# GNN kernel prologue: load waits split per input, scratch re-homed out of the edge buffer, weight folding moved earlier, start gate of the edge phase removed

A Trainium2 kernel in raw Bass, reviewed for correctness before it was run.

## The reference

~~~python
import numpy as np
import jax
import jax.numpy as jnp
def _softmax(x, axis=-1):
    return jax.nn.softmax(x, axis=axis)
def _gelu(x):
    return jax.nn.gelu(x, approximate=True)
def _silu(x):
    return jax.nn.silu(x)
def _sigmoid(x):
    return jax.nn.sigmoid(x)
def _layernorm(x, axis=-1, eps=1e-05):
    m = jnp.mean(x, axis=axis, keepdims=True)
    v = jnp.var(x, axis=axis, keepdims=True)
    return (x - m) / jnp.sqrt(v + eps)
def _scatter_add(tgt, idx, src, axis=0):
    return tgt.at[idx].add(src)
def _segment_sum(src, seg, n):
    return jax.ops.segment_sum(src, seg, n)
kernel_name = 'mk_gnn_resnorm_d2_gnn_r8_81a827'
def setup_inputs(seed: int=0):
    np.random.seed(seed)
    _w = jnp.asarray
    def _rec_inputs():
        import jax
        import jax.numpy as jnp
        _gk = jax.random.key(seed)
        x = -0.000202 + 1 * jax.random.normal(jax.random.fold_in(_gk, 1), (6250, 128), jnp.float32)
        src = jax.random.randint(jax.random.fold_in(_gk, 2), (100000,), 0, 6250, jnp.int32)
        dst = jax.random.randint(jax.random.fold_in(_gk, 3), (100000,), 0, 6250, jnp.int32)
        _o = jnp.argsort(dst, stable=True)
        src = src[_o]
        dst = dst[_o]
        edge_attr_128 = -8.62073e-06 + 0.999901 * jax.random.normal(jax.random.fold_in(_gk, 12), (100000, 128), jnp.float32)
        edge_type_100 = jax.random.randint(jax.random.fold_in(_gk, 14), (100000,), 0, 100, jnp.int32)
        return (x, src, dst, edge_attr_128, edge_type_100)
    x, src, dst, edge_attr_128, edge_type_100 = _rec_inputs()
    def _L0_gnn_setup():
        import jax, jax.numpy as jnp
        import numpy as np
        N_NODES, N_EDGES = (6250, 31250)
        IN_FEAT, OUT_FEAT, NUM_RELS, NUM_HEADS = (128, 128, 100, 4)
        key = jax.random.key(seed)
        ks = jax.random.split(key, 7)
        h = jax.random.normal(ks[0], (N_NODES, OUT_FEAT), dtype=jnp.float32)
        e = jax.random.normal(ks[1], (N_EDGES, IN_FEAT), dtype=jnp.float32)
        fc_w = jax.random.normal(ks[2], (NUM_HEADS * OUT_FEAT, IN_FEAT), dtype=jnp.float32) * 0.05
        attn = jax.random.normal(ks[3], (NUM_RELS, NUM_HEADS, OUT_FEAT), dtype=jnp.float32) * 0.05
        rel = jax.random.randint(ks[4], (N_EDGES,), 0, NUM_RELS, dtype=jnp.int64)
        src = jax.random.randint(ks[5], (N_EDGES,), 0, N_NODES, dtype=jnp.int64)
        dst = jax.random.randint(ks[6], (N_EDGES,), 0, N_NODES, dtype=jnp.int64)
        return {'h': h, 'e': e, 'fc_w': fc_w, 'attn': attn, 'rel': rel, 'src': src, 'dst': dst}
    _L0_gnn_all = _L0_gnn_setup()
    _L0_gnn_in = {k: v for k, v in _L0_gnn_all.items() if k in ('fc_w', 'attn')}
    del _L0_gnn_all
    def _L1_gnn_setup():
        import jax, jax.numpy as jnp
        import numpy as np
        N_NODES = 6250
        N_EDGES = 200000
        D = 128
        NEG_SLOPE = 0.01
        key = jax.random.key(seed)
        ks = jax.random.split(key, 8)
        features = jax.random.normal(ks[0], (N_NODES, D), dtype=jnp.float32)
        edge_index = jax.random.randint(ks[1], (2, N_EDGES), 0, N_NODES, dtype=jnp.int64)
        W = jax.random.normal(ks[2], (D, D), dtype=jnp.float32) * (1.0 / np.sqrt(D))
        b = jax.random.normal(ks[3], (D,), dtype=jnp.float32) * 0.01
        a1_w = jax.random.normal(ks[4], (D,), dtype=jnp.float32) * (1.0 / np.sqrt(D))
        a1_b = jax.random.normal(ks[5], (1,), dtype=jnp.float32) * 0.01
        a2_w = jax.random.normal(ks[6], (D,), dtype=jnp.float32) * (1.0 / np.sqrt(D))
        a2_b = jax.random.normal(ks[7], (1,), dtype=jnp.float32) * 0.01
        return {'features': features, 'edge_index': edge_index, 'W': W, 'b': b, 'a1_w': a1_w, 'a1_b': a1_b, 'a2_w': a2_w, 'a2_b': a2_b}
    _L1_gnn_all = _L1_gnn_setup()
    _L1_gnn_in = {k: v for k, v in _L1_gnn_all.items() if k in ('W', 'b', 'a1_w', 'a1_b', 'a2_w', 'a2_b')}
    del _L1_gnn_all
    return {'x': x, 'src': src, 'dst': dst, 'edge_attr_128': edge_attr_128, 'edge_type_100': edge_type_100, 'L0_gnn_fc_w': _L0_gnn_in['fc_w'], 'L0_gnn_attn': _L0_gnn_in['attn'], 'L1_gnn_W': _L1_gnn_in['W'], 'L1_gnn_b': _L1_gnn_in['b'], 'L1_gnn_a1_w': _L1_gnn_in['a1_w'], 'L1_gnn_a1_b': _L1_gnn_in['a1_b'], 'L1_gnn_a2_w': _L1_gnn_in['a2_w'], 'L1_gnn_a2_b': _L1_gnn_in['a2_b']}
def reference(x, src, dst, edge_attr_128, edge_type_100, L0_gnn_fc_w, L0_gnn_attn, L1_gnn_W, L1_gnn_b, L1_gnn_a1_w, L1_gnn_a1_b, L1_gnn_a2_w, L1_gnn_a2_b):
    import jax
    import jax.numpy as jnp
    def _L0_gnn_ref(h, e, fc_w, attn, rel, src, dst):
        import jax, jax.numpy as jnp
        import numpy as np
        N_NODES, N_EDGES = (6250, 31250)
        IN_FEAT, OUT_FEAT, NUM_RELS, NUM_HEADS = (128, 128, 100, 4)
        num_heads, out_feat = (attn.shape[1], attn.shape[2])
        f = (e @ fc_w.T).reshape(-1, num_heads, out_feat)
        w = attn[rel]
        feat = jnp.sum(jax.nn.leaky_relu(w * f, negative_slope=0.2), axis=1)
        msg = h[src] + feat
        return jax.ops.segment_sum(msg, dst, num_segments=h.shape[0])
    def _L1_gnn_ref(features, edge_index, W, b, a1_w, a1_b, a2_w, a2_b):
        import jax, jax.numpy as jnp
        import numpy as np
        N_NODES = 6250
        N_EDGES = 200000
        D = 128
        NEG_SLOPE = 0.01
        n = features.shape[0]
        h = features @ W.T + b
        s1 = h @ a1_w + a1_b[0]
        s2 = h @ a2_w + a2_b[0]
        src = edge_index[0]
        dst = edge_index[1]
        e = s1[src] + s2[dst]
        e = jnp.where(e >= 0, e, NEG_SLOPE * e)
        m = jax.ops.segment_max(e, src, num_segments=n)
        ex = jnp.exp(e - m[src])
        denom = jax.ops.segment_sum(ex, src, num_segments=n)
        att = ex / denom[src]
        out = jax.ops.segment_sum(att[:, None] * h[dst], src, num_segments=n)
        return out
    edge_index = jnp.stack([src, dst])
    x = _layernorm(x + _L0_gnn_ref(x, edge_attr_128, L0_gnn_fc_w, L0_gnn_attn, edge_type_100, src, dst), axis=-1)
    x = _layernorm(x + _L1_gnn_ref(x, edge_index, L1_gnn_W, L1_gnn_b, L1_gnn_a1_w, L1_gnn_a1_b, L1_gnn_a2_w, L1_gnn_a2_b), axis=-1)
    return x
_drawn_inputs = setup_inputs
def setup_inputs(seed=0):
    import zlib
    import numpy as np
    out = dict(_drawn_inputs(seed))
    spreads = {}
    factors = {'L1_gnn_b': 5.977}
    for name, (base, spread) in spreads.items():
        noise = np.random.default_rng([zlib.crc32(name.encode()), seed]).standard_normal(out[name].shape)
        drawn = base * np.exp(spread * noise) if base else spread * noise
        out[name] = jnp.asarray(drawn.astype(out[name].dtype))
    for name, factor in factors.items():
        out[name] = (out[name] * factor).astype(out[name].dtype)
    return out
~~~

## The kernel before

This version passed the check below.

Parts that the change does not touch are left out, as marked.

~~~python
from contextlib import ExitStack
import concourse.bass as bass
from concourse import mybir
ALU = mybir.AluOpType
ACT = mybir.ActivationFunctionType
AX = mybir.AxisListType
F32 = mybir.dt.float32
BF16 = mybir.dt.bfloat16
I32 = mybir.dt.int32
U16 = mybir.dt.uint16
F16 = mybir.dt.float16
P = 128
N = 6250
E = 100000
NP = P * -(-N // P)
BN = 122
BMUL, BSHIFT = 2149, 18
NS = -(-N // BN)
NX = NS * BN
NLAST = N - (NS - 1) * BN
PMAIN = 112
CHUNKS = [(q, min(q + 8, NS)) for q in range(0, NS, 8)]
HC = 4
HCHUNKS = NS // HC
TG = 4
GE = TG * P
G0 = 4 * -(-E // (4 * GE))
EP = G0 * GE
T0 = G0 * TG
HALF = T0 // 2
# ... lines 31 to 33 left out
W = 64
NREL, NH = 100, 4
D4 = NH * P
SLOTS = 4
S1 = 8
LAG = 5
AHEAD = 5
D1 = 4
HROW = P + 2
HX = P + 3
OROW = P + 1
BIG = 1.0e30
SLOPE0, SLOPE1, EPS = 0.2, 0.01, 1e-5
J = 32
PARTS3 = 3
RSLOTS = 4
RLAG = 3
CH = -(-T1 // P)
TS = CH * P * P
TRASH = 2 * TS
MAX_PASSES = max(-(-NP // W), GE // J)
PASS_IN = 16 * TG * G0 // SLOTS
PASS_SC = 16 * G0 // SLOTS
PAIR_BITS = 10
def build(nc, x, x_t, e, src_pg, dst_pg, dst_g, rel_g, fcT, attn, WT, Wn, b, a1, a1b, a2, a2b, out):
    with ExitStack() as ctx:
        def sb(name, shape, dt=F32):
            return ctx.enter_context(nc.sbuf_tensor(name, shape, dt))
        def sem(name):
            return ctx.enter_context(nc.semaphore(name))
        def sems(name, n):
            return [sem(f"{name}{i}") for i in range(n)]
        base_dram = nc.dram_tensor("base_dram", (2, G0), I32).ap()
        table = nc.dram_tensor("sorted_edges", (TRASH + NS * J, 1), F32).ap()
        h_dram = nc.dram_tensor("h_rows", (NX, HROW), F32).ap()
        loc_dram = nc.dram_tensor("sorted_sources", (TS // GE, GE), BF16).ap()
# ... lines 70 to 162 left out
        top_old = sb("top_old", [P, 2])
        dm = sb("dm", [P, SLOTS])
        decay = sb("decay", [P, SLOTS])
        el = sb("el", [P, 2, TG])
# ... lines 167 to 170 left out
        tmp = accT[:, :].bitcast(I32)
        dst_win = tmp[0:G0 // 2, 0:2 * GE].rearrange("p (j k) -> p j k", j=2)
        bk_i, t_a, t_b, pos_i = [tmp[:, 2 * GE + j * T0:2 * GE + (j + 1) * T0] for j in range(4)]
        cc, cum = [accT[0:NS, 2 * GE + j * T0:2 * GE + (j + 1) * T0] for j in (4, 5)]
        w_flat = w_sb[:, :, :, :].rearrange("p a b k -> p (a b k)")
        tab = w_flat[:, 0:2 * CH * P].rearrange("p (s k) -> p s k", s=2)
        tab_sum = e_sb[:, :, :, :].rearrange("p s u k -> p (s u k)")[:, 0:CH * P]
        src_i, dst_i = [w_flat[:, j * T0:(j + 1) * T0].bitcast(I32) for j in range(2)]
        mT = accT[:, 0:SLOTS * GE // 2].bitcast(BF16).rearrange("p (s k) -> p s k", s=SLOTS)
        pen = accT[:, S1 * GE // 2:S1 * GE // 2 + SLOTS * GE].rearrange("p (s k) -> p s k", s=SLOTS)
        hg_all = room[:, 0:S1 * TG * HROW].rearrange("p (s u k) -> p s u k", s=S1, u=TG)
        hg = [hg_all[:, k, :, :] for k in range(S1)]
# ... lines 183 to 186 left out
        loc_i = y_high[:, 0:CH * P].bitcast(I32)
        loc_b = hs[:, :, :].rearrange("p a k -> p (a k)")[:, GE:GE + CH * P // 2].bitcast(BF16)
        loc_row = z[:, 1, :, :].rearrange("p a k -> p (a k)").bitcast(BF16).rearrange("p (s k) -> p s k", s=RSLOTS)
        at_f, at_r = z_flat[0:NREL, 0:D4], z_flat[0:NREL, D4:2 * D4]
        pos = [y_flat[:, 0:T0], z_flat[:, 0:T0]]
        hs_flat = hs[:, :, :].rearrange("p a k -> p (a k)")
        spots = [f.rearrange("p (u k) -> p u k", u=TG)
                 for f in (z_flat[:, 0:GE], z_flat[:, GE:2 * GE], w_flat[:, GE:2 * GE], hs_flat[:, GE:2 * GE])]
        junk = hs[:, :, :].rearrange("p a k -> p (a k)")[:, 0:GE]
        sd = y_flat[:, 0:CH * P].bitcast(I32)
        ssf = y_high[:, 0:CH * P]
        s1_rest = accT[:, 0:G1]
        both = z_flat[:, 0:CH * P].bitcast(I32)
        msg_flat = msg[:, :, :, :].rearrange("p s u k -> p (s u k)")
        blk_f, live = [msg_flat[:, j * G1:(j + 1) * G1] for j in range(2)]
        ge = msg_flat[0:NS, 2 * G1:3 * G1]
        s1_parts = msg_flat[:, TG * HROW:TG * HROW + 2 * G1].bitcast(BF16)[:, 0:G1 * PARTS3].rearrange(
            "p (g c) -> p g c", c=PARTS3)
        before = accT[0:NS, 2 * GE:2 * GE + T0]
        before_v = before.rearrange("b (g u) -> b g u", u=TG)
        cum_v = cum.rearrange("b (g u) -> b g u", u=TG)
        bk_b = e_sb[:, 0, :, :].rearrange("p u k -> p (u k)").bitcast(BF16)[:, 0:T0]
        off = e_sb[:, 1, :, :].rearrange("p u k -> p (u k)").bitcast(F16)[:, 0:T0]
        pair_b = z[:, 1, :, :].rearrange("p a k -> p (a k)").bitcast(BF16)[:, 0:T0]
        in_pair = [y_high.bitcast(BF16)[:, j * T0:(j + 1) * T0] for j in range(2)]
        low_f, high_f = z_flat[:, 0:T0], y_high[:, 0:T0]
        low_i, high_i, pair_i = low_f.bitcast(I32), high_f.bitcast(I32), y_flat[:, 0:T0].bitcast(I32)
        one_row = xg[0:NS, :, :, :].rearrange("p s u k -> p (s u k)")[:, 0:T0]
        FP = [ctx.enter_context(nc.psum_tensor(f"FP{i}", [P, 2, 512], F32)) for i in range(2)]
        WP = [ctx.enter_context(nc.psum_tensor(f"WP{i}", [P, 512], F32)) for i in range(2)]
        def turned(q):
            return FP[q // HC % 2][0:BN, 0, q % HC * P:(q % HC + 1) * P]
        def h_raw(q):
            bank = (FP[q // HC % 2][0:BN, 1, :], WP[q // HC % 2][0:BN, :])[q % HC // 2]
            return bank[:, q % 2 * HX:(q % 2 + 1) * HX]
        EPS_T = ctx.enter_context(nc.psum_tensor("EP", [P, 512], F32))
        AP_ = ctx.enter_context(nc.psum_tensor("AP", [P, 512], F32))
        def rows_of(k):
            return FP[k % 2][:, 0, :]
        def back_of(k):
            return (EPS_T[:, 0:2 * TG * PARTS3], FP[0][:, 1, 0:2 * TG * PARTS3])[k % 2]
        def sums_of(k):
            return (AP_[:, 0:OROW], FP[1][:, 1, 0:OROW])[k % 2]
        s_load = sem("s_load")
        xt_in = sem("xt_in")
        acc_free = sem("acc_free")
        acc_zero = sem("acc_zero")
        s_wcen = sem("s_wcen")
        s_wcc = sem("s_wcc")
        o_zero = sem("o_zero")
        s_iota = sem("s_iota")
        dve_step = sem("dve_step")
        s_const = sem("s_const")
        s_basew = sem("s_basew")
        s_basef = sem("s_basef")
        s_baser = sem("s_baser")
        s_fillm = sem("s_fillm")
# ... lines 244 to 250 left out
        s_blk = sem("s_blk")
        s_rank = sem("s_rank")
        s_wa = sem("s_wa")
        s_wac = sem("s_wac")
        n_rs = sem("n_rs")
        fin_act = sem("fin_act")
        fin_dve = sem("fin_dve")
        s_picked = sem("s_picked")
        s_member = sem("s_member")
        s_pk = sem("s_pk")
        e_in = sems("e_in", SLOTS)
        rel_in = sems("rel_in", 2)
        xg_in = sems("xg_in", SLOTS)
        sc_in = sems("sc_in", SLOTS)
        s_long = sem("s_long")
        s_longd = sem("s_longd")
        s_bconst = sem("s_bconst")
        boh_ready = sem("boh_ready")
        joh_ready = sem("joh_ready")
# ... lines 270 to 338 left out
        decay_ready = sem("decay_ready")
        ed_ready = sem("ed_ready")
        pr_ready = sem("pr_ready")
        sm_read = sem("sm_read")
        spots_ready = sem("spots_ready")
        h_scaled = sem("h_scaled")
        step_done = sem("step_done")
        st_ready = sem("st_ready")
        s_out = sem("s_out")
        NLOADS = 14
        def pass_count(eng):
            eng.wait_ge(s_passes, 1)
            return eng.value_load(passes[0:1, 0:1], min_val=1, max_val=MAX_PASSES)
        def group_count(eng):
            eng.wait_ge(s_count, 1)
            return eng.value_load(more_groups[0:1, 0:1], min_val=0, max_val=G1 - G1_LEAST)
        def meet(eng, p):
            eng.sem_inc(pass_end, 1)
            eng.wait_ge(pass_go, p + 1)
            eng.sem_inc(meet_turn, 1)
        block = ctx.enter_context(nc.Block())
        @block.sync
        def _(sp):
            sp.dma_start(src_i[:, :], src_pg).then_inc(s_load, 16)
            sp.dma_start(dst_win[:, :, :], dst_g.rearrange("(p j k) -> p j k", j=2, k=GE)).then_inc(s_load, 16)
            sp.dma_start(dst_i[:, :], dst_pg).then_inc(s_load, 16)
            sp.dma_start(fc_sb[:, :], fcT).then_inc(s_load, 16)
            sp.dma_start(at_f[:, :], attn).then_inc(s_load, 16)
            sp.dma_start(wt_sb[:, 0:P], WT).then_inc(s_load, 16)
            sp.dma_start(w_out[:, :], Wn).then_inc(s_load, 16)
            for rep, row in ((b_rep[:, 0:P], b), (a_rep[:, 0, :], a2), (a_rep[:, 1, :], a1)):
                sp.dma_start(rep, row.rearrange("(o k) -> o k", o=1).to_broadcast([P, P])).then_inc(s_load, 16)
            for j, (col, bias) in enumerate(((a2, a2b), (a1, a1b))):
                sp.dma_start(a_col[:, j:j + 1], col.rearrange("(k o) -> k o", o=1)).then_inc(s_load, 16)
                sp.dma_start(ab_rep[:, j:j + 1],
                             bias.rearrange("(o k) -> o k", o=1).to_broadcast([P, 1])).then_inc(s_load, 16)
            sp.wait_ge(s_basef, 1)
            sp.dma_start(base_dram.rearrange("c (p j) -> p c j", j=2), bas_f[:, :, :]).then_inc(s_basew, 16)
            sp.wait_ge(s_basew, 16)
            sp.dma_start(win_rep[:, :, :].rearrange("p c g -> p (c g)"),
                         base_dram.rearrange("(o c) g -> o (c g)", o=1).to_broadcast([P, 2 * G0])
                         ).then_inc(s_baser, 16)
            sp.wait_ge(s_fillm, 1)
            sp.dma_start(table[0:TRASH, :].rearrange("(c p r) k -> p c (r k)", p=P, r=D4),
                         zero.rearrange("p (o r) -> p o r", o=1).to_broadcast([P, TRASH // (P * D4), D4])
                         ).then_inc(s_filled, 16)
            sp.wait_ge(acc_free, 1)
            sp.dma_start(accT[:, 0:N], x_t).then_inc(xt_in, 16)
            sp.wait_ge(s_pk, 1)
            def group(g, k, lead):
                if not lead:
                    sp.wait_ge(f_done, 2 * (g - SLOTS + 1))
                sp.dma_start(e_sb[:, k % SLOTS, :, :],
                             e[bass.ds(g * P, P), :].rearrange("p (u k) -> p u k", u=TG)).then_inc(e_in[k % SLOTS], 16)
                if k >= 2 or not lead:
                    sp.wait_ge(rel_absd, g - 1)
                sp.dma_start(rel_sb[:, k % 2, :],
                             rel_g[bass.ds(g, 1), :].to_broadcast([NREL, GE])).then_inc(rel_in[k % 2], 16)
            with sp.Fori(0, pass_count(sp)) as p:
                for k in range(SLOTS):
# ... lines 399 to 401 left out
                for k in range(SLOTS):
                    sp.wait_ge(sc_in[k], PASS_SC * (p + 1))
                    sp.sem_inc(sp_turn, 1)
                sp.wait_ge(pass_end, 4)
                for signal in (*pass_sems, pass_end):
                    sp.sem_clear(signal)
                sp.sem_inc(pass_go, 1)
            for side_of in range(2):
                sp.dma_start(tab[:, side_of, :].rearrange("p (c r) -> p c r", r=P),
                             table[side_of * TS:(side_of + 1) * TS, :].rearrange("(c p r) k -> p c (r k)", p=P, r=P)
                             ).then_inc(s_srt, 16)
            def sources(g, k, lead):
                if not lead:
                    sp.wait_ge(mT_ready, g - RSLOTS + 1)
                sp.dma_start(loc_row[:, k % RSLOTS, :],
                             loc_dram[bass.ds(g, 1), :].to_broadcast([P, GE])).then_inc(loc_in[k % RSLOTS], 16)
            for c in range(HCHUNKS):
                sp.wait_ge(n_hb, HC * (c + 1))
# ... lines 420 to 445 left out
        def _(pool):
# ... lines 447 to 457 left out
            def scatter(g, k, lead):
# ... lines 459 to 461 left out
                elif not lead:
                    pool.wait_ge(sc_in[SLOTS - 1], PASS_SC * p + g * 4)
                pool.sem_inc(pool_turn, 1)
                pool.indirect_dma_start(table[:, :], bass.IndirectOffsetOnAxis(ap=ridx[:, k:k + 1], axis=0),
                                        runs[:, k, :], None).then_inc(sc_in[k], 16)
# ... lines 467 to 486 left out
            def group1(g, k, lead):
                pool.wait_ge(i1_ready, g + 1)
                if not lead:
                    pool.wait_ge(step_done, g - S1 + 5)
                pool.sem_inc(pool_turn, 1)
                for u in range(TG):
                    pool.indirect_dma_start(hg[k][:, u, :], None, h_dram[:, :], bass.IndirectOffsetOnAxis(
# ... lines 494 to 502 left out
            for q0, q1 in CHUNKS:
                full = min(q1, NS - 1)
                pool.wait_ge(fin_act, q1 // 2)
                pool.wait_ge(fin_dve, q1 // 2)
                pool.dma_start(out[q0 * BN:full * BN, :].rearrange("(b p) k -> p b k", p=BN)[PMAIN:BN, :, :],
                               xn[PMAIN:BN, q0:full, :]).then_inc(out_small, 16)
            pool.wait_ge(out_small, 16 * len(CHUNKS))
        @block.scalar
        def _(act):
            act.wait_ge(s_const, 2)
            act.wait_ge(s_pk, 1)
            def numbers(g, k, lead):
                if not lead:
                    act.wait_ge(xg_in[k], PASS_IN * p + 16 * TG + (g - k - SLOTS) * 16)
                nc.scalar.activation(pks[:, k, :], pk[:, bass.ds(g, 1), :].rearrange("p o k -> p (o k)"),
                                     ACT.Copy).then_inc(pk_ready, 1)
            def relation(g, k, lead):
                act.wait_ge(rel_in[k % 2], 16 + (g - k % 2) * 8)
                if not (lead and k == 0):
                    act.wait_ge(rel_ready, g)
# ... lines 523 to 529 left out
            def copy(g, k, lead, u):
                act.wait_ge(w_done, TG * g + u + 1)
                if u % 2 == 0 and not (lead and 2 * k + u // 2 < 2):
                    act.wait_ge(z_done, 2 * g + u // 2 - 1)
                nc.scalar.activation(w_sb[:, u // 2, u % 2, :], WP[u % 2][:, :], ACT.Copy).then_inc(w_copied, 1)
            def blocks(g, k, lead):
                if k >= 2 or not lead:
                    act.wait_ge(r_done, g - 1)
                for u in range(TG):
                    ins = nc.scalar.activation(boh[:, k % 2, u, :],
                                               onehot[:, :, bass.ds(g * TG + u, 1)].rearrange("p b o -> p (b o)"),
                                               ACT.Identity, bias=0.0, scale=pay[:, bass.ds(g * TG + u, 1)])
# ... lines 542 to 604 left out
            def decays(g, k, lead):
                act.wait_ge(m_ready, g + 1)
                if k >= SLOTS or not lead:
                    act.wait_ge(st_ready, g - 3)
                nc.scalar.activation(decay[:, k % SLOTS:k % SLOTS + 1], dm[:, k % SLOTS:k % SLOTS + 1], ACT.Exp).then_inc(decay_ready, 1)
            def probs(g, k, lead):
                act.wait_ge(ed_ready, g + 1)
# ... lines 612 to 667 left out
        def _(pe):
            for q in range(NS):
                pe.wait_ge(s_oh, q + 1)
                for hf in range(2):
                    mm = pe.matmul(WP[hf][0:NS, 0:HALF], sel[:, NS - 1 - q:2 * NS - 1 - q],
                                   onehot[:, q, hf * HALF:(hf + 1) * HALF], start=(q == 0), stop=(q == NS - 1))
            mm.then_inc(s_cnt, 1)
            pe.wait_ge(s_pad, 1)
            pe.matmul(EPS_T[0:NS, 0:1], tri[0:NS, 0:NS], pad_f[:, :], start=True, stop=True).then_inc(s_bb, 1)
            pe.wait_ge(s_long, 1)
            pe.matmul(AP_[:, 0:NS], ones[0:NS, :], long_diag[:, :], start=True, stop=True).then_inc(s_longd, 1)
            pe.wait_ge(s_ge, 1)
            pe.wait_ge(s_passes, 1)
            pe.matmul(AP_[:, 0:G1], ones[0:NS, :], ge[:, :], start=True, stop=True).then_inc(s_bb, 1)
            pe.wait_ge(s_tb, 1)
            for m in range(NS // 2):
                if m >= 2:
                    pe.wait_ge(s_picked, m - 1)
                for hf in range(2):
                    part = slice(hf * HALF, (hf + 1) * HALF)
                    pe.matmul(FP[m % 2][:, hf, 0:HALF], tri_b[:, :], onehot[:, 2 * m, part], start=True, stop=False)
                    pe.matmul(FP[m % 2][:, hf, 0:HALF], tri_high[:, :], onehot[:, 2 * m + 1, part], start=False,
                              stop=False)
                    mm = pe.matmul(FP[m % 2][:, hf, 0:HALF], pair_col[:, m:m + 1].to_broadcast([P, P]), off[:, part],
                                   start=False, stop=True)
                mm.then_inc(s_rank, 1)
            pe.matmul(WP[0][:, 0:2], w_out[:, :], a_col[:, :], start=True, stop=True).then_inc(s_wa, 1)
            pe.wait_ge(s_wac, 1)
            pe.matmul(WP[1][:, 0:HX], cen[:, :], wt_sb[:, :], start=True, stop=True).then_inc(s_wcen, 1)
            pe.wait_ge(s_wcc, 1)
            pe.wait_ge(s_const, 2)
            def products(g, k, lead, u):
                pair = 2 * g + u // 2
                if u == 0:
                    pe.wait_ge(e_in[k], 16 + (g - k) * 4)
                if u % 2 == 0 and not (lead and 2 * k + u // 2 < 2):
                    pe.wait_ge(z_done, pair - 1)
                mm = pe.matmul(FP[u // 2][:, u % 2, :], e_sb[:, k, u, :], fc_sb[:, :],
                               start=True, stop=True)
                if u % 2 == 1:
# ... lines 708 to 712 left out
                for j in range(3):
                    mm = pe.matmul(WP[u % 2][:, :], rel_oh[:, k % 2, u * P:(u + 1) * P], at_p[:, j, :],
                                   start=(j == 0), stop=(j == 2))
                mm.then_inc(w_done, 1)
            def aggregate(g, k, lead):
# ... lines 718 to 721 left out
                for u in range(TG):
                    mm = pe.matmul(AP_[:, 0:W], msg[:, k % 2, u, :], doh[:, k % 2, u, :], start=(u == 0),
                                   stop=(u == TG - 1))
                mm.then_inc(agg_done, 1)
            def compact(g, k, lead):
# ... lines 727 to 730 left out
                for u in range(TG):
                    mm = pe.matmul(EPS_T[0:NS, 0:J], boh[:, k % 2, u, :], joh[:, k % 2, u, :],
                                   start=(u == 0), stop=(u == TG - 1))
                mm.then_inc(r_done, 1)
# ... lines 735 to 771 left out
            pe.wait_ge(t_cast, 1)
            pe.transpose(EPS_T[0:NS, 0:BN], h_sb[:, :, HX - 1], ident[0:BN, 0:BN]).then_inc(n_s1t, 1)
            pe.wait_ge(n_s1c, 1)
            pe.matmul(AP_[:, 0:G1], s1t[:, :], bg[:, :], start=True, stop=True).then_inc(n_s1g, 1)
# ... lines 776 to 825 left out
        def _(dve):
# ... lines 827 to 835 left out
            v.memset(one_row[:, :], 1.0)
            v.memset(off[:, :], 0.0)
            v.memset(neg_big[:, :], -BIG)
            v.memset(eps_col[:, :], EPS)
# ... lines 840 to 850 left out
            v.tensor_scalar(ident[:, :], iota_row[:, :], iota_col[:, 0:1], None, ALU.is_equal)
            v.tensor_scalar(cen[:, :], iota_row[:, :], iota_col[:, 0:1], None, ALU.is_equal)
            v.tensor_scalar(ident_b[:, :], iota_row[:, :], iota_col[:, 0:1], None, ALU.is_equal)
            v.tensor_scalar(tri[:, :], iota_row[:, :], iota_col[:, 0:1], None, ALU.is_gt)
            link(v.tensor_scalar(tri_b[:, :], iota_row[:, :], iota_col[:, 0:1], None, ALU.is_gt))
            v.tensor_scalar(cen[:, :], cen[:, :], 1.0 / P, None, ALU.subtract)
            cols = ident_b[:, 0:NS].rearrange("p (m c) -> p m c", c=2)
            v.tensor_scalar(tri_high[:, :], tri_b[:, :], float(1 << PAIR_BITS), None, ALU.mult)
            v.scalar_tensor_tensor(pair_col[:, :], cols[:, :, 1], float(1 << PAIR_BITS), cols[:, :, 0], ALU.mult,
                                   ALU.add)
            dve.wait_ge(s_load, 16 * NLOADS)
            v.tensor_reduce(bas_f[:, 1, :], dst_win[:, :, :], AX.X, ALU.max)
            link(v.tensor_reduce(bas_f[:, 0, :], dst_win[:, :, :], AX.X, ALU.min))
            v.tensor_tensor(bas_f[:, 1, :], bas_f[:, 1, :], bas_f[:, 0, :], ALU.subtract).then_inc(s_basef, 1)
            link(v.tensor_scalar(bk_i[:, :], src_i[:, :], BMUL, None, ALU.mult))
            link(v.tensor_scalar(bk_i[:, :], bk_i[:, :], BSHIFT, None, ALU.arith_shift_right))
            link(v.tensor_copy(bk_b[:, :], bk_i[:, :]))
            for q in range(NS):
                v.tensor_scalar(onehot[:, q, :], bk_b[:, :], float(q), None, ALU.is_equal).then_inc(s_oh, 1)
            link(v.tensor_copy(at_p[:, 0, :], at_f[:, :]))
            link(v.tensor_tensor(at_r[:, :], at_f[:, :], at_p[:, 0, :], ALU.subtract))
            link(v.tensor_copy(at_p[:, 1, :], at_r[:, :]))
            link(v.tensor_tensor(at_f[:, :], at_r[:, :], at_p[:, 1, :], ALU.subtract))
            v.tensor_copy(at_p[:, 2, :], at_f[:, :]).then_inc(s_const, 1)
            dve.wait_ge(s_const, 2)
            link(v.memset(pos[1], 0.0))
            link(v.tensor_scalar(pos_i[:, :], bk_i[:, :], 1, None, ALU.bitwise_and))
            link(v.tensor_copy(odd_b[:, :], pos_i[:, :]))
            link(v.tensor_scalar(pos_i[:, :], bk_i[:, :], 1, None, ALU.arith_shift_right))
            v.tensor_copy(pair_b, pos_i[:, :])
            v.tensor_scalar(pk[:, :, :].rearrange("p g u -> p (g u)"), src_i[:, :], N - 1, None, ALU.min)
            v.scalar_tensor_tensor(t_b[:, :], bk_i[:, :], float(BN), src_i[:, :], ALU.mult, ALU.subtract)
            link(v.tensor_scalar(t_a[:, :], dst_i[:, :], 256, P - 1, ALU.mult, ALU.add))
            v.tensor_tensor(pay[:, :], t_a[:, :], t_b[:, :], ALU.add)
            dve.wait_ge(s_baser, 16)
            v.tensor_tensor(dloc[:, :].rearrange("p (g u) -> p g u", u=TG),
                            dst_i[:, :].rearrange("p (g u) -> p g u", u=TG),
                            base_rep.rearrange("p (g o) -> p g o", o=1).to_broadcast([P, G0, TG]), ALU.subtract)
            link(v.tensor_reduce(passes[:, :], span_rep, AX.X, ALU.max))
            link(v.tensor_scalar(passes[:, :], passes[:, :], W, None, ALU.add))
            link(v.tensor_scalar(passes[:, :], passes[:, :], W.bit_length() - 1, None, ALU.arith_shift_right))
            dve.wait_ge(s_cnt, 1)
            for hf in range(2):
                link(v.tensor_copy(cc[:, hf * HALF:(hf + 1) * HALF], WP[hf][0:NS, 0:HALF]))
            link(v.tensor_tensor_scan(cum[:, :], one_row[:, :], cc[:, :], 0.0, ALU.mult, ALU.add))
            link(v.tensor_scalar(tot_i[:, :], cum[:, T0 - 1:T0], 1.0, float(GE - 1), ALU.max, ALU.add))
            link(v.tensor_scalar(tot_i[:, :], tot_i[:, :], 9, 9, ALU.arith_shift_right, ALU.logical_shift_left))
            v.tensor_copy(pad_f[:, :], tot_i[:, :]).then_inc(s_pad, 1)
            link(v.tensor_tensor(before, cum[:, :], cc[:, :], ALU.subtract))
            v.tensor_tensor(off[0:NS, :].rearrange("b (g u) -> b g u", u=TG), before_v,
                            before_v[:, :, 0:1].to_broadcast([NS, G0, TG]), ALU.subtract).then_inc(s_tb, 1)
            link(v.tensor_tensor(left[:, :], cum_v[:, :, TG - 1], before_v[:, :, 0], ALU.subtract))
            link(v.tensor_reduce(longest[:, :], left[:, :], AX.X, ALU.max))
            v.tensor_scalar(long_diag[:, :], ident[0:NS, 0:NS], longest[:, 0:1], None, ALU.mult).then_inc(s_long, 1)
            dve.wait_ge(s_bb, 1)
# ... lines 906 to 908 left out
            dve.wait_ge(s_longd, 1)
            link(v.tensor_reduce(long_all[:, :], AP_[:, 0:NS], AX.X, ALU.max))
            link(v.tensor_scalar(run_passes[:, :], long_all[:, :], float(J - 1), None, ALU.add))
            link(v.tensor_scalar(run_passes[:, :], run_passes[:, :], J.bit_length() - 1, None, ALU.arith_shift_right))
            link(v.tensor_tensor(passes[:, :], passes[:, :], run_passes[:, :], ALU.max))
            v.tensor_scalar(shift[:, :], passes[:, :], float(J), float(J), ALU.mult, ALU.subtract).then_inc(s_passes, 1)
            dve.wait_ge(s_passes, 1)
            link(v.scalar_tensor_tensor(first[:, :], first[:, :], shift[0:NS, 0:1], trash[:, :], ALU.add, ALU.subtract))
            v.tensor_scalar(spot[:, :], before_v[:, :, 0], first[:, 0:1], None, ALU.add)
            link(v.tensor_scalar(left[:, :], left[:, :], shift[0:NS, 0:1], None, ALU.subtract))
            link(v.scalar_tensor_tensor(spot_m[:, :], left[:, :], 0.0, spot[:, :], ALU.is_gt, ALU.mult))
            dve.sem_inc(acc_free, 1)
            v.memset(accT[:, N:], 0.0).then_inc(acc_zero, 1)
            v.tensor_scalar(spot_i[:, :], spot_m[:, :], trash[:, 0:1], None, ALU.add)
            link(v.tensor_scalar(ge[:, :], iota_i[0:NS, 0:G1], float(GE), None, ALU.mult))
            v.tensor_scalar(ge[:, :], ge[:, :], end_f[:, 0:1], None, ALU.is_ge).then_inc(s_ge, 1)
            dve.wait_ge(s_bb, 2)
            link(v.tensor_copy(blk_f[:, :], AP_[:, 0:G1]))
            v.tensor_scalar(bg[:, :], blk_f[0:NS, :], iota_col[0:NS, 0:1], None, ALU.is_equal)
            link(v.memset(start_b[:, 0:1], 1.0))
            link(v.tensor_tensor(start_b[:, 1:G1], blk_f[:, 1:G1], blk_f[:, 0:G1 - 1], ALU.not_equal))
            v.tensor_scalar(start_b[:, :], start_b[:, :], -2.0 * BIG, BIG, ALU.mult, ALU.add)
            v.tensor_scalar(blk_i[:, :], blk_f[:, :], float(OROW), None, ALU.mult).then_inc(s_blk, 1)
            link(v.tensor_scalar(live[:, :], blk_f[:, :], float(NS), None, ALU.is_lt))
            link(v.tensor_reduce(n_live[:, :], live[:, :], AX.X, ALU.add))
            link(v.tensor_scalar(more_groups[:, :], n_live[:, :], float(S1 - 1), None, ALU.add))
            link(v.tensor_scalar(more_groups[:, :], more_groups[:, :], S1.bit_length() - 1, S1.bit_length() - 1,
                                 ALU.arith_shift_right, ALU.logical_shift_left))
            v.tensor_scalar(more_groups[:, :], more_groups[:, :], G1_LEAST, None, ALU.subtract).then_inc(s_count, 1)
            def members_of(m):
                if m >= 2:
                    dve.wait_ge(s_picked, m - 1)
                v.tensor_scalar(in_pair[m % 2], pair_b, float(m), None, ALU.is_equal).then_inc(s_member, 1)
            members_of(0)
            for m in range(NS // 2):
# ... lines 944 to 947 left out
                v.copy_predicated(pos[m % 2].rearrange("p (a c) -> p a c", a=2),
                                  in_pair[m % 2].bitcast(U16).rearrange("p (a c) -> p a c", a=2),
                                  FP[m % 2][:, :, 0:HALF]).then_inc(s_picked, 1)
            dve.wait_ge(s_picked, NS // 2)
            link(v.tensor_tensor(pair_i, pos[0], pos[1], ALU.add))
            v.tensor_scalar(high_i, pair_i, PAIR_BITS, None, ALU.arith_shift_right)
            link(v.tensor_scalar(low_i, pair_i, (1 << PAIR_BITS) - 1, None, ALU.bitwise_and))
            link(v.copy_predicated(low_f, odd_b[:, :].bitcast(U16), high_f))
            v.tensor_scalar(rank[:, :], low_i, shift[:, 0:1], None, ALU.subtract)
            dve.wait_ge(s_wa, 1)
            v.memset(wt_sb[:, P:P + 1], 0.0)
            v.memset(b_rep[:, P:P + 1], 1.0)
            v.tensor_copy(wt_sb[:, P + 1:HX], WP[0][:, 0:2]).then_inc(s_wac, 1)
            for j in range(2):
                link(v.tensor_tensor_reduce(dot[:, :], b_rep[:, 0:P], a_rep[:, j, :], 1.0, 0.0, ALU.mult, ALU.add,
                                            dm[:, j:j + 1]))
            link(v.tensor_tensor(b_rep[:, P + 1:HX], dm[:, 0:2], ab_rep[:, :], ALU.add))
            dve.wait_ge(s_wcen, 1)
            link(v.tensor_copy(wt_sb[:, :], WP[1][:, 0:HX]))
            dve.sem_inc(s_wcc, 1)
            dve.wait_ge(s_filled, 16)
            dve.wait_ge(acc_zero, 1)
            dve.wait_ge(xt_in, 16)
            dve.sem_inc(s_pk, 1)
            def window(g, k, lead):
                if k >= 2 or not lead:
                    dve.wait_ge(agg_done, g - 1)
                v.tensor_tensor(doh[:, k % 2, :, :],
                                iota_row[:, 0:W].rearrange("p (o w) -> p o w", o=1).to_broadcast([P, TG, W]),
                                dloc[:, bass.ds(g * TG, TG)].rearrange("p (u o) -> p u o", o=1)
                                .to_broadcast([P, TG, W]), ALU.is_equal).then_inc(doh_ready, 1)
            def records(g, k, lead):
                if not (lead and k < 2):
# ... lines 981 to 998 left out
            def slope(g, k, lead):
# ... lines 1000 to 1002 left out
                v.scalar_tensor_tensor(y[:, :, :, :], z[:, :, :, :], SLOPE0, z[:, :, :, :], ALU.mult,
                                       ALU.max).then_inc(y_done, 1)
            def halve(g, k, lead):
                dve.wait_ge(y_done, g + 1)
# ... lines 1007 to 1037 left out
            with dve.Fori(0, pass_count(dve)) as p:
# ... lines 1039 to 1045 left out
                accumulate(G0 - 2, SLOTS - 2, False)
                v.tensor_scalar(dloc[:, :], dloc[:, :], float(W), None, ALU.subtract).then_inc(win_step, 1)
                dve.wait_ge(joh_ready, G0)
                v.tensor_scalar(rank[:, :], rank[:, :], float(J), None, ALU.add).then_inc(win_step, 1)
                dve.wait_ge(r_copied, 2 * G0)
                v.tensor_scalar(spot[:, :], spot[:, :], float(J), None, ALU.subtract).then_inc(win_step, 1)
                v.tensor_scalar(left[:, :], left[:, :], float(J), None, ALU.add).then_inc(win_step, 1)
                dve.wait_ge(win_step, 7 * p + 4)
# ... lines 1054 to 1058 left out
                dve.wait_ge(acc_done, G0)
                v.tensor_scalar(base_rep, base_rep, W, NP, ALU.add, ALU.min).then_inc(win_step, 1)
                dve.wait_ge(win_step, 7 * p + 7)
                meet(dve, p)
# ... lines 1063 to 1148 left out
            def edge_lrelu(g, k, lead):
                dve.wait_ge(edge_summed, g + 1)
                v.scalar_tensor_tensor(el[:, 1, :], el[:, 0, :], SLOPE1, el[:, 0, :], ALU.mult,
                                       ALU.max).then_inc(edge_sloped, 1)
            def edge_shift(g, k, lead):
                dve.wait_ge(edge_sloped, g + 1)
                if k >= 2 or not lead:
                    dve.wait_ge(pr_ready, g - 1)
                v.tensor_tensor(ed[:, k % 2, :], el[:, 1, :], sm[:, :, 1], ALU.subtract).then_inc(ed_ready, 1)
            def maximum(g, k, lead):
                dve.wait_ge(pen_ready, g + 1)
# ... lines 1160 to 1163 left out
            def max_old(g, k, lead):
                if k >= 1 or not lead:
                    dve.wait_ge(m_ready, g)
                v.tensor_tensor(top_old[:, :], top[:, :], start_b[:, bass.ds(g, 1)].to_broadcast([P, 2]),
                                ALU.min).then_inc(old_ready, 1)
            def max_raw(g, k, lead):
                dve.wait_ge(v_done, g + 1)
                dve.wait_ge(old_ready, g + 1)
                v.scalar_tensor_tensor(top[:, 0:1], vmax[:, :], s1g[:, bass.ds(g, 1)], top_old[:, 0:1], ALU.add,
                                       ALU.max).then_inc(raw_ready, 1)
            def part(at, j):
                return mparts[:, bass.ds(at, 1), 1, j:j + 1].rearrange("p o a -> p (o a)")
            def max_lrelu(g, k, lead, at):
                dve.wait_ge(raw_ready, g + 1)
                v.scalar_tensor_tensor(top[:, 1:2], top[:, 0:1], SLOPE1, top[:, 0:1], ALU.mult, ALU.max)
                v.scalar_tensor_tensor(part(at, 0), top[:, 0:1], SLOPE1, top[:, 0:1], ALU.mult,
                                       ALU.max).then_inc(top_ready, 1)
            def max_rest(g, k, lead, at):
                dve.wait_ge(top_ready, g + 1)
# ... lines 1183 to 1185 left out
                v.tensor_tensor(part(at, 1), top[:, 1:2], part(at, 0), ALU.subtract)
                v.tensor_tensor(dm[:, k % SLOTS:k % SLOTS + 1], top_old[:, 1:2], top[:, 1:2], ALU.subtract).then_inc(rest_ready, 1)
            def max_out(g, k, lead, at):
                dve.wait_ge(rest_ready, g + 1)
                v.tensor_tensor(part(at, 2), rest[:, :], part(at, 1), ALU.subtract).then_inc(m_ready, 1)
            dve.wait_ge(s_ssf, 1)
            def spread(g, k, lead):
# ... lines 1193 to 1266 left out
def kernel(x, src, dst, edge_attr_128, edge_type_100, L0_gnn_fc_w, L0_gnn_attn, L1_gnn_W, L1_gnn_b, L1_gnn_a1_w,
# ... lines 1268 to 1296 left out
    args = [nc.dram_tensor(k, a.shape, mybir.dt.from_np(a.dtype), kind="ExternalInput").ap()
            for k, a in arrays.items()]
    args.append(nc.dram_tensor("out_x2", (N, P), F32, kind="ExternalOutput").ap())
# ... lines 1300 to 1303 left out
~~~

## The change

The change shortens the prologue before the layer-0 edge passes. Source indices and destination windows get their own semaphores, so the one-hot work starts as soon as `src_i` lands instead of after all fourteen loads. The scratch views `bk_b` and `off` move from `e_sb` into `boh` and `doh`. With `e_sb` free, SP can prefetch edge features and ScalarE can begin its first groups while the rank loop still runs, so the `s_pk` gate is dropped. The small weight-folding products move ahead of the rank loop, and TensorE waits on `s_picked` before it reuses the `FP` banks.

~~~diff
--- before.py
+++ after.py
@@ -204,10 +204,10 @@
             "p (g c) -> p g c", c=PARTS3)
         before = accT[0:NS, 2 * GE:2 * GE + T0]
         before_v = before.rearrange("b (g u) -> b g u", u=TG)
         cum_v = cum.rearrange("b (g u) -> b g u", u=TG)
-        bk_b = e_sb[:, 0, :, :].rearrange("p u k -> p (u k)").bitcast(BF16)[:, 0:T0]
-        off = e_sb[:, 1, :, :].rearrange("p u k -> p (u k)").bitcast(F16)[:, 0:T0]
+        bk_b = boh[:, :, :, :].rearrange("p s u k -> p (s u k)").bitcast(BF16)[:, 0:T0]
+        off = doh[:, :, :, :].rearrange("p s u k -> p (s u k)").bitcast(F16)[:, 0:T0]
         pair_b = z[:, 1, :, :].rearrange("p a k -> p (a k)").bitcast(BF16)[:, 0:T0]
         in_pair = [y_high.bitcast(BF16)[:, j * T0:(j + 1) * T0] for j in range(2)]
         low_f, high_f = z_flat[:, 0:T0], y_high[:, 0:T0]
         low_i, high_i, pair_i = low_f.bitcast(I32), high_f.bitcast(I32), y_flat[:, 0:T0].bitcast(I32)
@@ -227,8 +227,10 @@
             return (EPS_T[:, 0:2 * TG * PARTS3], FP[0][:, 1, 0:2 * TG * PARTS3])[k % 2]
         def sums_of(k):
             return (AP_[:, 0:OROW], FP[1][:, 1, 0:OROW])[k % 2]
         s_load = sem("s_load")
+        s_src = sem("s_src")
+        s_win = sem("s_win")
         xt_in = sem("xt_in")
         acc_free = sem("acc_free")
         acc_zero = sem("acc_zero")
         s_wcen = sem("s_wcen")
@@ -256,9 +258,8 @@
         fin_act = sem("fin_act")
         fin_dve = sem("fin_dve")
         s_picked = sem("s_picked")
         s_member = sem("s_member")
-        s_pk = sem("s_pk")
         e_in = sems("e_in", SLOTS)
         rel_in = sems("rel_in", 2)
         xg_in = sems("xg_in", SLOTS)
         sc_in = sems("sc_in", SLOTS)
@@ -344,9 +345,9 @@
         h_scaled = sem("h_scaled")
         step_done = sem("step_done")
         st_ready = sem("st_ready")
         s_out = sem("s_out")
-        NLOADS = 14
+        NLOADS = 12
         def pass_count(eng):
             eng.wait_ge(s_passes, 1)
             return eng.value_load(passes[0:1, 0:1], min_val=1, max_val=MAX_PASSES)
         def group_count(eng):
@@ -358,10 +359,10 @@
             eng.sem_inc(meet_turn, 1)
         block = ctx.enter_context(nc.Block())
         @block.sync
         def _(sp):
-            sp.dma_start(src_i[:, :], src_pg).then_inc(s_load, 16)
-            sp.dma_start(dst_win[:, :, :], dst_g.rearrange("(p j k) -> p j k", j=2, k=GE)).then_inc(s_load, 16)
+            sp.dma_start(src_i[:, :], src_pg).then_inc(s_src, 16)
+            sp.dma_start(dst_win[:, :, :], dst_g.rearrange("(p j k) -> p j k", j=2, k=GE)).then_inc(s_win, 16)
             sp.dma_start(dst_i[:, :], dst_pg).then_inc(s_load, 16)
             sp.dma_start(fc_sb[:, :], fcT).then_inc(s_load, 16)
             sp.dma_start(at_f[:, :], attn).then_inc(s_load, 16)
             sp.dma_start(wt_sb[:, 0:P], WT).then_inc(s_load, 16)
@@ -383,9 +384,8 @@
                          zero.rearrange("p (o r) -> p o r", o=1).to_broadcast([P, TRASH // (P * D4), D4])
                          ).then_inc(s_filled, 16)
             sp.wait_ge(acc_free, 1)
             sp.dma_start(accT[:, 0:N], x_t).then_inc(xt_in, 16)
-            sp.wait_ge(s_pk, 1)
             def group(g, k, lead):
                 if not lead:
                     sp.wait_ge(f_done, 2 * (g - SLOTS + 1))
                 sp.dma_start(e_sb[:, k % SLOTS, :, :],
@@ -509,9 +509,8 @@
             pool.wait_ge(out_small, 16 * len(CHUNKS))
         @block.scalar
         def _(act):
             act.wait_ge(s_const, 2)
-            act.wait_ge(s_pk, 1)
             def numbers(g, k, lead):
                 if not lead:
                     act.wait_ge(xg_in[k], PASS_IN * p + 16 * TG + (g - k - SLOTS) * 16)
                 nc.scalar.activation(pks[:, k, :], pk[:, bass.ds(g, 1), :].rearrange("p o k -> p (o k)"),
@@ -678,8 +677,12 @@
             pe.matmul(AP_[:, 0:NS], ones[0:NS, :], long_diag[:, :], start=True, stop=True).then_inc(s_longd, 1)
             pe.wait_ge(s_ge, 1)
             pe.wait_ge(s_passes, 1)
             pe.matmul(AP_[:, 0:G1], ones[0:NS, :], ge[:, :], start=True, stop=True).then_inc(s_bb, 1)
+            pe.matmul(WP[0][:, 0:2], w_out[:, :], a_col[:, :], start=True, stop=True).then_inc(s_wa, 1)
+            pe.wait_ge(s_wac, 1)
+            pe.matmul(WP[1][:, 0:HX], cen[:, :], wt_sb[:, :], start=True, stop=True).then_inc(s_wcen, 1)
+            pe.wait_ge(s_wcc, 1)
             pe.wait_ge(s_tb, 1)
             for m in range(NS // 2):
                 if m >= 2:
                     pe.wait_ge(s_picked, m - 1)
@@ -690,12 +693,9 @@
                               stop=False)
                     mm = pe.matmul(FP[m % 2][:, hf, 0:HALF], pair_col[:, m:m + 1].to_broadcast([P, P]), off[:, part],
                                    start=False, stop=True)
                 mm.then_inc(s_rank, 1)
-            pe.matmul(WP[0][:, 0:2], w_out[:, :], a_col[:, :], start=True, stop=True).then_inc(s_wa, 1)
-            pe.wait_ge(s_wac, 1)
-            pe.matmul(WP[1][:, 0:HX], cen[:, :], wt_sb[:, :], start=True, stop=True).then_inc(s_wcen, 1)
-            pe.wait_ge(s_wcc, 1)
+            pe.wait_ge(s_picked, NS // 2)
             pe.wait_ge(s_const, 2)
             def products(g, k, lead, u):
                 pair = 2 * g + u // 2
                 if u == 0:
@@ -857,17 +857,20 @@
             cols = ident_b[:, 0:NS].rearrange("p (m c) -> p m c", c=2)
             v.tensor_scalar(tri_high[:, :], tri_b[:, :], float(1 << PAIR_BITS), None, ALU.mult)
             v.scalar_tensor_tensor(pair_col[:, :], cols[:, :, 1], float(1 << PAIR_BITS), cols[:, :, 0], ALU.mult,
                                    ALU.add)
-            dve.wait_ge(s_load, 16 * NLOADS)
-            v.tensor_reduce(bas_f[:, 1, :], dst_win[:, :, :], AX.X, ALU.max)
-            link(v.tensor_reduce(bas_f[:, 0, :], dst_win[:, :, :], AX.X, ALU.min))
-            v.tensor_tensor(bas_f[:, 1, :], bas_f[:, 1, :], bas_f[:, 0, :], ALU.subtract).then_inc(s_basef, 1)
+            dve.wait_ge(s_src, 16)
             link(v.tensor_scalar(bk_i[:, :], src_i[:, :], BMUL, None, ALU.mult))
             link(v.tensor_scalar(bk_i[:, :], bk_i[:, :], BSHIFT, None, ALU.arith_shift_right))
             link(v.tensor_copy(bk_b[:, :], bk_i[:, :]))
             for q in range(NS):
                 v.tensor_scalar(onehot[:, q, :], bk_b[:, :], float(q), None, ALU.is_equal).then_inc(s_oh, 1)
+                if q == NS // 2:
+                    dve.wait_ge(s_win, 16)
+                    v.tensor_reduce(bas_f[:, 1, :], dst_win[:, :, :], AX.X, ALU.max)
+                    link(v.tensor_reduce(bas_f[:, 0, :], dst_win[:, :, :], AX.X, ALU.min))
+                    v.tensor_tensor(bas_f[:, 1, :], bas_f[:, 1, :], bas_f[:, 0, :], ALU.subtract).then_inc(s_basef, 1)
+            dve.wait_ge(s_load, 16 * NLOADS)
             link(v.tensor_copy(at_p[:, 0, :], at_f[:, :]))
             link(v.tensor_tensor(at_r[:, :], at_f[:, :], at_p[:, 0, :], ALU.subtract))
             link(v.tensor_copy(at_p[:, 1, :], at_r[:, :]))
             link(v.tensor_tensor(at_f[:, :], at_r[:, :], at_p[:, 1, :], ALU.subtract))
@@ -921,8 +924,19 @@
             v.memset(accT[:, N:], 0.0).then_inc(acc_zero, 1)
             v.tensor_scalar(spot_i[:, :], spot_m[:, :], trash[:, 0:1], None, ALU.add)
             link(v.tensor_scalar(ge[:, :], iota_i[0:NS, 0:G1], float(GE), None, ALU.mult))
             v.tensor_scalar(ge[:, :], ge[:, :], end_f[:, 0:1], None, ALU.is_ge).then_inc(s_ge, 1)
+            dve.wait_ge(s_wa, 1)
+            v.memset(wt_sb[:, P:P + 1], 0.0)
+            v.memset(b_rep[:, P:P + 1], 1.0)
+            v.tensor_copy(wt_sb[:, P + 1:HX], WP[0][:, 0:2]).then_inc(s_wac, 1)
+            for j in range(2):
+                link(v.tensor_tensor_reduce(dot[:, :], b_rep[:, 0:P], a_rep[:, j, :], 1.0, 0.0, ALU.mult, ALU.add,
+                                            dm[:, j:j + 1]))
+            link(v.tensor_tensor(b_rep[:, P + 1:HX], dm[:, 0:2], ab_rep[:, :], ALU.add))
+            dve.wait_ge(s_wcen, 1)
+            link(v.tensor_copy(wt_sb[:, :], WP[1][:, 0:HX]))
+            dve.sem_inc(s_wcc, 1)
             dve.wait_ge(s_bb, 2)
             link(v.tensor_copy(blk_f[:, :], AP_[:, 0:G1]))
             v.tensor_scalar(bg[:, :], blk_f[0:NS, :], iota_col[0:NS, 0:1], None, ALU.is_equal)
             link(v.memset(start_b[:, 0:1], 1.0))
@@ -953,23 +967,11 @@
             v.tensor_scalar(high_i, pair_i, PAIR_BITS, None, ALU.arith_shift_right)
             link(v.tensor_scalar(low_i, pair_i, (1 << PAIR_BITS) - 1, None, ALU.bitwise_and))
             link(v.copy_predicated(low_f, odd_b[:, :].bitcast(U16), high_f))
             v.tensor_scalar(rank[:, :], low_i, shift[:, 0:1], None, ALU.subtract)
-            dve.wait_ge(s_wa, 1)
-            v.memset(wt_sb[:, P:P + 1], 0.0)
-            v.memset(b_rep[:, P:P + 1], 1.0)
-            v.tensor_copy(wt_sb[:, P + 1:HX], WP[0][:, 0:2]).then_inc(s_wac, 1)
-            for j in range(2):
-                link(v.tensor_tensor_reduce(dot[:, :], b_rep[:, 0:P], a_rep[:, j, :], 1.0, 0.0, ALU.mult, ALU.add,
-                                            dm[:, j:j + 1]))
-            link(v.tensor_tensor(b_rep[:, P + 1:HX], dm[:, 0:2], ab_rep[:, :], ALU.add))
-            dve.wait_ge(s_wcen, 1)
-            link(v.tensor_copy(wt_sb[:, :], WP[1][:, 0:HX]))
-            dve.sem_inc(s_wcc, 1)
             dve.wait_ge(s_filled, 16)
             dve.wait_ge(acc_zero, 1)
             dve.wait_ge(xt_in, 16)
-            dve.sem_inc(s_pk, 1)
             def window(g, k, lead):
                 if k >= 2 or not lead:
                     dve.wait_ge(agg_done, g - 1)
                 v.tensor_tensor(doh[:, k % 2, :, :],
~~~

## The check

The check is the build for the chip, then a run in the instruction-level simulator with its race detector on. The run must end, and the outputs must be finite and agree with the reference within bounds. The ways it can end:

A. it passes
B. a data race: two accesses to the same memory (SBUF, PSUM or DRAM) that nothing orders, a PSUM bank conflict among them
C. a semaphore race: a wait that different increments can meet, or an increment or clear that is not ordered with a wait and can change what the wait sees
D. deadlock or hang: instructions wait on each other for ever, whether the build finds the cycle, the simulator stops, or the run times out
E. NaN or inf turns up in an output or on the way
F. wrong values: finite, but they differ from the reference by more than the check allows
G. a read of memory that was never written or still holds another tile's data, or an access out of bounds
H. the build refuses the kernel: no space, an operand or instruction that the hardware rules do not allow, or a check of the builder such as low-precision accumulation
I. the chip stops the program with an error

## The review, before the run

**Removal of `s_pk`.** SP and ACT now enter their pass loops on `pass_count`, which waits for `s_passes`. The question is what DVE writes or reads after `s_passes` that these engines touch early.
- `pk` and `pay` are written before the `shift` instruction that increments `s_passes`, so `numbers` and `blocks` read finished data.
- `e_sb`: the visible prologue views were `bk_b` and `off`, both moved. `tab_sum` belongs to a later phase.
- `xg`: `one_row` is last read by the scan, before `s_pad` and `s_passes`. Pool's gathers follow `pk_ready`, which follows `s_passes`.
- `w_sb` (`src_i`, `dst_i`): ACT's `copy` waits for `w_done`. PE reaches that only after `s_picked` 26, past every DVE read.
- `accT`: DVE itself still waits for `acc_zero` and `xt_in`.
- `table`: DVE still waits for `s_filled`. If `records` builds `joh`, scatters follow through `joh_ready`, `r_done` and `r_copied`.

**`bk_b` in `boh`.** T0 = 784 bf16 elements are needed. `boh` holds 2·4·52 = 416 elements. It carries `pay` values up to about 1.6 million exactly, so it must be fp32, which gives 832 bf16 slots. DVE's last read is the one-hot loop. ACT's first write to `boh` follows `s_passes`.

**`off` in `doh`.** `doh` holds 2·4·64 = 512 elements. It multiplies the fp32 `msg`, so it should be fp32, giving 1024 f16 slots against 784. PE reads `off` until the last rank matmul. DVE's first `window` write comes after `s_picked` 26, whose `copy_predicated` consumes that matmul's PSUM result.

**Load counts.** There were 14 loads, and two now have private semaphores. The rest are `dst_i`, `fc_sb`, `at_f`, `wt_sb` and `w_out` (5), three broadcasts and four column/bias loads, so 12 matches `NLOADS`. `dst_win` occupies `accT` columns 0–1023 and `bk_i` starts at 1024, so early one-hot work cannot collide with that DMA. `s_win` guards the reductions placed after q = 26. SP issues every load before it waits on `s_basef`, so there is no cycle.

**Moved weight folding.** PE waits for `s_passes` before writing `WP[0][:, 0:2]`. DVE's `cc` copies from `WP` precede that. DVE increments `s_ge` before it waits on `s_wa`. PE passes `s_ge`, issues the `ge` product and then the weight product, so the handshake closes. `s_wac`, `s_wcen` and `s_wcc` keep their order, with one increment each. `w_out`, `a_col` and `wt_sb` are ordered by DVE's `s_load` wait ahead of `s_passes`. `AP_` is read after `s_bb` 2, and PE does not reuse it until after `s_picked` 26.

**PSUM reuse.** `products` writes `FP` for the first pairs without a `z_done` wait. The old cover was `s_wcc` after the rank loop. The new `pe.wait_ge(s_picked, NS // 2)` replaces it, and 26 increments meet the 26 awaited. `WP` is free because PE waited for `s_wcc`.

**Deadlock.** SP's k = 2 wait on `rel_absd` needs ACT's `relation(0)`, which needs only `rel_in[0]`. ACT's first `copy` waits for PE, PE waits for the DVE rank loop, and that loop depends only on PE's earlier matmuls. No cycle appears.

**Numerics.** The arithmetic and operand dtypes are unchanged. `dm` is used for the folded bias and is rewritten only in layer 1.

**Least trust.** ACT's lost gate used to order everything, including `rank` and `spot_i`, both written after `s_passes`. If `joh` were built outside DVE, or `ridx` copied without a wait on `r_done` or `w_done` before it, that would now race. `records` in DVE and the `r_copied` pairing suggest both are covered. A second doubt is `dot`, whose storage is not shown. If it shared `z` or `y`, the earlier fold would spoil `pos` or `pair_b`. The visible view list does not place it there.

Chances: A 75%, B 12%, C 1%, D 3%, E 1%, F 3%, G 2%, H 2%, I 1%.

Forecast: A.

## The result

The version failed with a data race.

~~~text
RaceCondition: Single-core race (core 0)
READ(rank_pay) without proper synchronization with prior op WRITE(rank_pay) which is DVE instruction #203, but this READ is only synchronized with DVE instructions through #202.
Prior Instruction I-30675 : DVE TensorScalarPtr wait:S[dve_step]>=50 out=[dt.float32@rank_pay_set:[[1568, 128], [1, 784]]] in=[dt.int32@z_set:[[2048, 128], [1, 784]], dt.float32@shift_set:[[1, 128], [1, 1]]] op0=AluOpType.subtract reverse0=False op1=AluOpType.bypass reverse1=False apply_transpose=False is_tensor_scalar_addr=False is_scalar_tensor_tensor=False is_tensor_tensor_scan=False negate_second_output=False 
Current Instruction I-30694 : DVE TensorTensor out=[dt.float32@joh_set:[[256, 128], [1, 128]]] in=[dt.float32@iota_row_set:[[128, 128], [0, 4], [1, 32]], dt.float32@rank_pay_set:[[1568, 128], [1, 4], [0, 32]]] op=AluOpType.is_equal  update:S[joh_ready]++1
~~~

## The repair

A later version passed the same check. Against the failing version:

~~~diff
--- before.py
+++ after.py
@@ -961,19 +961,19 @@
                 dve.wait_ge(s_rank, m + 1)
                 v.copy_predicated(pos[m % 2].rearrange("p (a c) -> p a c", a=2),
                                   in_pair[m % 2].bitcast(U16).rearrange("p (a c) -> p a c", a=2),
                                   FP[m % 2][:, :, 0:HALF]).then_inc(s_picked, 1)
             dve.wait_ge(s_picked, NS // 2)
             link(v.tensor_tensor(pair_i, pos[0], pos[1], ALU.add))
             v.tensor_scalar(high_i, pair_i, PAIR_BITS, None, ALU.arith_shift_right)
             link(v.tensor_scalar(low_i, pair_i, (1 << PAIR_BITS) - 1, None, ALU.bitwise_and))
             link(v.copy_predicated(low_f, odd_b[:, :].bitcast(U16), high_f))
-            v.tensor_scalar(rank[:, :], low_i, shift[:, 0:1], None, ALU.subtract)
+            link(v.tensor_scalar(rank[:, :], low_i, shift[:, 0:1], None, ALU.subtract))
             dve.wait_ge(s_filled, 16)
             dve.wait_ge(acc_zero, 1)
             dve.wait_ge(xt_in, 16)
             def window(g, k, lead):
                 if k >= 2 or not lead:
                     dve.wait_ge(agg_done, g - 1)
                 v.tensor_tensor(doh[:, k % 2, :, :],
                                 iota_row[:, 0:W].rearrange("p (o w) -> p o w", o=1).to_broadcast([P, TG, W]),
                                 dloc[:, bass.ds(g * TG, TG)].rearrange("p (u o) -> p u o", o=1)
~~~

## Why

The fault is a same-engine read-after-write on VectorE. The write is the last step of the rank computation:

`v.tensor_scalar(rank[:, :], low_i, shift[:, 0:1], None, ALU.subtract)`

It carries no `link(...)` and increments nothing. The race report names it as the prior instruction: a subtract on `rank_pay_set`, with inputs from `z_set` (`low_i`) and `shift_set`. The current instruction is the `is_equal` between `iota_row` and four columns of `rank_pay_set`. It writes `joh_set` and increments `joh_ready`, so the first pass of building `joh` runs against a `rank` whose completion nothing has established.

The definition of `link` is left out. Its use, and the `wait:S[dve_step]>=50` on the rank write, fit a helper that increments `dve_step` and makes the next instruction wait for it. Read that way, the wait on the rank write covers `link(v.copy_predicated(low_f, ...))` just before it. That fits the report: the read is ordered through DVE instruction 202, and the rank write is 203.

Before the change the bare write was safe because of what followed it. The weight-folding block came next in DVE order:
- `v.tensor_copy(wt_sb[:, P + 1:HX], ...).then_inc(s_wac, 1)`, whose increment returned to DVE through PE and `dve.wait_ge(s_wcen, 1)`;
- two linked `tensor_tensor_reduce` instructions, a linked `tensor_tensor` and a linked `tensor_copy`.

Each of these made DVE wait for a DVE instruction later than the rank write. The detector counts DVE instructions as a prefix ("through #202"), so such a wait covered the rank write as well.

The change moved that whole block up, ahead of `dve.wait_ge(s_bb, 2)`, and its waits went with it. What remains in the printed code between the rank write and the pass loop is `dve.wait_ge(s_filled, 16)`, `dve.wait_ge(acc_zero, 1)` and `dve.wait_ge(xt_in, 16)`, then `pass_count(dve)`, which waits for `s_passes`.
- `s_filled` and `xt_in` come from DMAs on SP, started after `s_fillm` and `acc_free`. `acc_free` is raised before the rank write.
- `acc_zero` comes from a DVE memset that stands before the rank write.
- `s_passes` comes from the `shift` instruction, also before it.

None of the four implies that instruction 203 has finished.

The repair changes one line: it wraps the rank write in `link(...)`. DVE then waits for that write to complete before it goes on, so the `joh` reads are ordered. This puts in the missing dependency and does not merely hide it from the check. The rest of the printed hunk is context.

The other parts of the change stayed in the repaired version, which passed: the removal of `s_pk`, the new homes of `bk_b` and `off`, the split load semaphores and the wait on `s_picked` on PE. None of them is the cause. `dve.sem_inc(s_pk, 1)` was a signal from DVE to SP and ACT and never a wait on DVE, and the repaired version passed without it.

The body of `records` and the order of calls in the loop are left out. The evidence therefore does not settle how many DVE instructions stand between the write and the read.

## On a chip

Harm on a chip is possible but not shown. The Trainium skill's VectorE page measures that the next Vector operation with no semaphore between can read stale data: every element of a per-partition scalar, or the last columns of a tile just written. It also says that one intervening Vector operation removed the effect, and the code between this write and this read is partly left out.

## The review in hindsight

The review came close: its "Least trust" paragraph names `rank` as written after `s_passes`. It then dismissed the risk with "If `joh` were built outside DVE ... that would now race." This assumes that a producer and a consumer both on DVE are ordered by program order.

The printed code shows otherwise. Almost every dependent DVE step is wrapped in `link(...)` or followed by a DVE wait on a semaphore that it or a later DVE step raises, as in `dve.wait_ge(y_done, g + 1)` and `dve.wait_ge(edge_sloped, g + 1)`. The rank write was neither.

The second slip is an omission under "Moved weight folding". Its "so the handshake closes" is right, and counts and deadlock were checked for the block in its new place. What the block's links had covered in its old place was not asked. Listing the waits left after the rank write (`s_filled`, `acc_zero`, `xt_in`, `s_passes`) would have shown that none follows its completion.

The findings on `boh`, `doh`, `NLOADS` and the `FP` banks stand; the repaired version kept those lines and passed.

## What to carry to other kernels

When a block that contains waits is moved, check the place it left as well as the place it goes to: an unsignalled write just before it may have been ordered only by the block's own waits. For each bare write on an engine, find the first later wait or explicit drain on that same engine that implies its completion, and see that it stands before that engine's first read of the data. Program order on VectorE does not make a read-after-write safe, as the Trainium skill's VectorE page states and the race detector enforces here.
